# Embedding lookup, pairwise field dot products and a three-layer MLP

A Trainium2 kernel in raw Bass, and a series of changes to it. Each change is traced through the code, then its result is given.

Four tiles of 128 samples pass through the kernel. Most embedding rows are gathered by GpSimd and transposed by PE (`turn`); the fields in `FOUND` are looked up on chip by multiplying a table, split into `high` and `low`, with one-hot `marks` that DVE and ACT build (`find`). ACT copies both kinds of result out of a ring of PSUM banks into `rowsT`. PE then forms each sample's Gram matrix, DVE and ACT regroup it into 351 pair products, and PE runs the layers `l1`, `l2` and `l3` through the two banks of `chain`. `steps()` fixes one order that PE, DVE and ACT all walk, and counting semaphores such as `taken`, `marks_used`, `spread` and `y_ready` order the engines.

## The inputs

The reference program's inputs, by name, type and shape:

~~~text
dense_ctx: float32 [512, 16]
ids: int32 [512, 27]
tbl_0: float32 [1250, 128]
tbl_1: float32 [1000, 128]
tbl_2: float32 [1000, 128]
tbl_3: float32 [1250, 128]
tbl_4: float32 [12500, 128]
tbl_5: float32 [12500, 128]
tbl_6: float32 [1250, 128]
tbl_7: float32 [125000, 128]
tbl_8: float32 [1000, 128]
tbl_9: float32 [12500, 128]
tbl_10: float32 [1250, 128]
tbl_11: float32 [1250, 128]
tbl_12: float32 [1000, 128]
tbl_13: float32 [1250, 128]
tbl_14: float32 [12500, 128]
tbl_15: float32 [1000, 128]
tbl_16: float32 [12500, 128]
tbl_17: float32 [1000, 128]
tbl_18: float32 [1000, 128]
tbl_19: float32 [1250, 128]
tbl_20: float32 [1250, 128]
tbl_21: float32 [12500, 128]
tbl_22: float32 [1000, 128]
tbl_23: float32 [1000, 128]
tbl_24: float32 [1250, 128]
tbl_25: float32 [1000, 128]
tbl_26: float32 [12500, 128]
W_top1: float32 [367, 512]
b_top1: float32 [512]
W_top2: float32 [512, 256]
b_top2: float32 [256]
W_top3: float32 [256, 1]
~~~

## The kernel

This version passes the check below.

~~~python
from contextlib import ExitStack
import concourse.bass as bass
from concourse import mybir
F32 = mybir.dt.float32
F32R = mybir.dt.float32r
I32 = mybir.dt.int32
ALU = mybir.AluOpType
ACT = mybir.ActivationFunctionType
B, F, D = 512, 27, 128
DENSE, H1, H2 = 16, 512, 256
P = 128
STRIP = 32
BANK = 512
M1, M2 = H1 // P, H2 // P
TILES = [(b, P) for b in range(0, B, P)]
ROWS, ROWS_EACH = 1000, 8
TP = ROWS // ROWS_EACH
TP_EVEN = TP // 16 * 16
FOUND = [(1, 0), (2, 0), (8, 0), (12, 0), (15, 0), (17, 128), (18, 128), (22, 128), (23, 256), (25, 256)]
JOBS = [(s0, B - s0) for _, s0 in FOUND]
NEEDED = [len([1 for s0, _ in JOBS if s0 <= b0]) for b0, _ in TILES]
MARK_SIZE = 1024
def chunks(n):
    return 1 << (MARK_SIZE // n).bit_length() - 1
UNITS = [(j, c, c + chunks(n)) for j, (_, n) in enumerate(JOBS) for c in range(0, ROWS_EACH, chunks(n))]
HELPED = 3
BY_ACT = [u for u in UNITS if u[0] < HELPED and u[2] == ROWS_EACH]
BY_DVE = [u for u in UNITS if u not in BY_ACT]
MARK_BUFS, RAW_BUFS, SPLIT_BUFS, ROW_BUFS = 5, 3, 3, 2
def units_of(j):
    return [u for u in UNITS if u[0] == j]
def through(units, j):
    return len([u for u in units if u[0] <= j])
PLACES = [f for f in range(F) if f not in [x for x, _ in FOUND]] + [f for f, _ in FOUND[::-1]]
def place_of(j):
    return F - 1 - j
N_GATHERED = [F - n for n in NEEDED]
SLOTS = max(N_GATHERED)
AT_ID = [sum(N_GATHERED[:i]) for i in range(len(TILES))]
PER_BANK = BANK // P
GROUPS = [[range(g, min(g + PER_BANK, ng)) for g in range(0, ng, PER_BANK)] for ng in N_GATHERED]
TURN_BANKS = 2
K_STEPS = (F - 1) // 2
PAIRS = F * K_STEPS
BLOCKS = -(-(PAIRS + DENSE) // P)
PAIRS_IN = [min(P, PAIRS - c * P) for c in range(BLOCKS)]
K_IN = [min(P, PAIRS + DENSE - c * P) for c in range(BLOCKS)]
DENSE_AT = PAIRS_IN[-1]
PART_BLOCKS = [[0], list(range(1, BLOCKS))]
EARLY = P // K_STEPS + 1
WARM = 5
WARM_FIRST = 4
WARM_SECOND = 5
def steps():
    turns = [[("turn", i, g) for g in range(len(GROUPS[i]))] for i in range(len(TILES))]
    order = []
    first = NEEDED[0]
    for j in range(first):
        order += [("find", j), turns[0].pop(0)]
    order += turns[0]
    for i in range(len(TILES)):
        t = turns[i + 1] if i + 1 < len(TILES) else []
        lo, hi = NEEDED[i], NEEDED[min(i + 1, len(TILES) - 1)]
        cut = [lo + (hi - lo) * x // 3 for x in range(4)]
        f = [[("find", j) for j in range(cut[x], cut[x + 1])] for x in range(3)]
        l2 = [("l2", i - 1)] if 0 < i < len(TILES) - 1 else []
        l3 = [("l3", i - 1)] if i else []
        if i + 1 < len(TILES):
            order += [("gram", i, 0)] + t[:1] + [("gram", i, 1)] + l2 + f[0] + t[1:2] + l3
        else:
            order += [("gram", i, 0)] + l3 + [("gram", i, 1)]
        if i + 1 == len(TILES):
            order += [("warm", WARM)]
        order += [("pairs", i, 0)] + t[2:3] + [("pairs", i, 1)] + f[1]
        if i + 2 < len(TILES):
            order += t[3:4] + f[2] + t[4:] + [("l1", i)]
        else:
            order += [("l1", i)] + t[3:4] + [("l2", i)] + t[4:]
    order += [("l3", i)]
    return order
STEPS = steps()
RING = [s for s in STEPS if s[0] in ("find", "turn")]
FIRST_RING = len([s for s in STEPS[:STEPS.index(("gram", 0, 0))] if s in RING])
TURNS = [s for s in STEPS if s[0] == "turn"]
def marks_order():
    made, used, before = 0, 0, []
    for s in STEPS:
        n = min(len(UNITS), used + MARK_BUFS)
        before.append(UNITS[made:n])
        made = max(made, n)
        if s[0] == "find":
            used += len(units_of(s[1]))
    return before
def build(nc, ids, found_ids, tables, w1, w2, small, denseT, out):
    ctx = ExitStack()
    with ctx:
        def sb(name, shape, dt=F32):
            return ctx.enter_context(nc.sbuf_tensor(name, shape, dt))
        def pb(name, shape):
            return ctx.enter_context(nc.psum_tensor(name, shape, F32))
        def sem(name):
            return ctx.enter_context(nc.semaphore(name))
        ids_sb = sb("ids_sb", [P, sum(N_GATHERED)], I32)
        rows = sb("rows", [P, ROW_BUFS, SLOTS, D])
        rowsT = sb("rowsT", [P, B * F])
        rowsT_f = rowsT[:, :].rearrange("p (b f) -> p f b", f=F)
        raw = sb("raw", [TP, RAW_BUFS, ROWS_EACH * D])
        high = sb("high", [TP, SPLIT_BUFS, ROWS_EACH * D], F32R)
        low = sb("low", [TP, SPLIT_BUFS, ROWS_EACH * D], F32R)
        fids = sb("fids", [len(FOUND), B], I32)
        fids_r = sb("fids_r", [len(FOUND), B], F32R)
        pick = sb("pick", [len(FOUND), len(FOUND), P], F32R)
        row_no_i = sb("row_no_i", [P, ROWS_EACH], I32)
        row_no = sb("row_no", [P, ROWS_EACH])
        away = sb("away", [TP, MARK_SIZE])
        marks = sb("marks", [TP, MARK_BUFS, MARK_SIZE], F32R)
        gram = sb("gram", [P, F + K_STEPS, STRIP])
        pairs = sb("pairs", [P, F, K_STEPS])
        pairs_flat = pairs[:, :, :].rearrange("p a k -> p (a k)")
        zT = sb("zT", [P, BLOCKS, B])
        w1_sb = sb("w1_sb", [P, BLOCKS, H1])
        w2_sb = sb("w2_sb", [P, M1, H2])
        small_sb = sb("small_sb", [P, M1 + M2 + M2])
        b1_sb, b2_sb, w3_sb = small_sb[:, 0:M1], small_sb[:, M1:M1 + M2], small_sb[:, M1 + M2:]
        h1T = sb("h1T", [P, M1, P])
        h2T = sb("h2T", [P, M2, P])
        y_sb = sb("y_sb", [1, B])
        ident = sb("ident", [P, P])
        turn_ps = pb("turn_ps", [P, TURN_BANKS, BANK])
        ids_ps = pb("ids_ps", [P, 2, BANK])
        gram_ps = pb("gram_ps", [P, STRIP, STRIP])
        chain = pb("chain", [P, 2, BANK])
        ids_in = sem("ids_in")
        fids_in = sem("fids_in")
        raw_in = [sem(f"raw_in{r}") for r in range(RAW_BUFS)]
        w1_in = sem("w1_in")
        w2_in = sem("w2_in")
        small_in = sem("small_in")
        dense_in = sem("dense_in")
        ident_zero = sem("ident_zero")
        ident_ready = sem("ident_ready")
        row_no_made = sem("row_no_made")
        row_no_ready = sem("row_no_ready")
        gram_cleared = sem("gram_cleared")
        pick_ready = sem("pick_ready")
        fids_ready = sem("fids_ready")
        row_in = [[sem(f"row_in{r}_{s}") for s in range(SLOTS)] for r in range(ROW_BUFS)]
        high_ready = sem("high_ready")
        low_ready = sem("low_ready")
        spread = sem("spread")
        marked = sem("marked")
        marked_too = sem("marked_too")
        away_ready = sem("away_ready")
        marks_used = sem("marks_used")
        turned = sem("turned")
        taken = sem("taken")
        products = sem("products")
        regrouped = sem("regrouped")
        repeated = sem("repeated")
        early_ready = sem("early_ready")
        late_ready = sem("late_ready")
        paired = sem("paired")
        z_ready = sem("z_ready")
        l1_done = sem("l1_done")
        h1_ready = sem("h1_ready")
        l2_done = sem("l2_done")
        h2_ready = sem("h2_ready")
        l3_done = sem("l3_done")
        y_ready = sem("y_ready")
        out_done = sem("out_done")
        def ring_bank(step):
            e = RING.index(step)
            if e < FIRST_RING and e % (TURN_BANKS + 2) >= TURN_BANKS:
                at = (e % (TURN_BANKS + 2) - TURN_BANKS) * STRIP // 2
                return gram_ps[:, at:at + STRIP // 2, :].rearrange("p g j -> p (g j)")
            return turn_ps[:, e % (TURN_BANKS + 2 if e < FIRST_RING else TURN_BANKS), :]
        def mark_of(unit, c):
            n = JOBS[unit[0]][1]
            return marks[:, UNITS.index(unit) % MARK_BUFS, (c - unit[1]) * n:(c - unit[1] + 1) * n]
        def marks_of(unit):
            j, c0, c1 = unit
            return marks[:, UNITS.index(unit) % MARK_BUFS, 0:(c1 - c0) * JOBS[j][1]].rearrange(
                "p (c b) -> p c b", c=c1 - c0)
        def window(n, a0, a1):
            flat = gram[0:n, :, :].rearrange("p j i -> p (j i)")
            start = flat[:, (a0 + 1) * STRIP + a0:]
            return bass.AP(start.tensor, start.offset,
                           [list(start.ap[0]), [STRIP + 1, a1 - a0], [STRIP, K_STEPS]])
        block = ctx.enter_context(nc.Block())
        @block.sync
        def _(sp):
            sp.dma_start(ids_sb[:, :], ids).then_inc(ids_in, 16)
            sp.dma_start(fids[:, :], found_ids).then_inc(fids_in, 16)
            for k, (f, _) in enumerate(FOUND):
                if k >= RAW_BUFS:
                    sp.wait_ge(low_ready, k - RAW_BUFS + 1)
                whole = tables[f].rearrange("(p r) d -> p (r d)", r=ROWS_EACH)
                for p0, p1 in ((0, TP_EVEN), (TP_EVEN, TP)):
                    sp.dma_start(raw[p0:p1, k % RAW_BUFS, :], whole[p0:p1, :]).then_inc(raw_in[k % RAW_BUFS], 16)
                if k == 1:
                    sp.dma_start(small_sb[:, :], small).then_inc(small_in, 16)
            sp.dma_start(zT[DENSE_AT:DENSE_AT + DENSE, BLOCKS - 1, :], denseT).then_inc(dense_in, 16)
            for c in range(BLOCKS):
                sp.dma_start(w1_sb[0:K_IN[c], c, :], w1[c * P:c * P + K_IN[c], :]).then_inc(w1_in, 16)
            sp.dma_start(w2_sb[:, :, :], w2.rearrange("(m p) n -> p m n", p=P)).then_inc(w2_in, 16)
            sp.wait_ge(y_ready, len(TILES))
            sp.dma_start(out, y_sb[:, :]).then_inc(out_done, 16)
            sp.wait_ge(out_done, 16)
        @block.gpsimd
        def _(pool):
            nc.gpsimd.memset(ident[:, :], 0.0).then_inc(ident_zero, 1)
            pool.wait_ge(ident_zero, 1)
            nc.gpsimd.affine_select(out=ident[:, :], in_=ident[:, :], compare_op=ALU.not_equal, fill=1.0,
                                    base=0, pattern=[[-1, P]], channel_multiplier=1).then_inc(ident_ready, 1)
            nc.gpsimd.iota(row_no_i[:, :], pattern=[[1, ROWS_EACH]], base=0,
                           channel_multiplier=ROWS_EACH).then_inc(row_no_made, 1)
            for i, (_, n) in enumerate(TILES):
                if i == 0:
                    pool.wait_ge(ids_in, 16)
                for s in range(N_GATHERED[i]):
                    if i >= ROW_BUFS and s % PER_BANK == 0:
                        pool.wait_ge(turned, TURNS.index(("turn", i - ROW_BUFS, s // PER_BANK)) + 1)
                    nc.gpsimd.indirect_dma_start(
                        out=rows[0:n, i % ROW_BUFS, s, :], out_offset=None, in_=tables[PLACES[s]],
                        in_offset=bass.IndirectOffsetOnAxis(ap=ids_sb[0:n, AT_ID[i] + s:AT_ID[i] + s + 1], axis=0),
                    ).then_inc(row_in[i % ROW_BUFS][s], 16)
        @block.tensor
        def _(pe):
            def use_ring(step):
                e = RING.index(step)
                banks = TURN_BANKS + 2 if e < FIRST_RING else TURN_BANKS
                if e >= banks:
                    pe.wait_ge(taken, e - banks + 1)
                return ring_bank(step)
            def spread_ids(j):
                b0, n = JOBS[j]
                if j < HELPED:
                    if j >= 2:
                        pe.wait_ge(away_ready, j - 1)
                    nc.tensor.matmul(chain[:, j % 2, 0:n], pick[:, j, :], fids_r[:, b0:b0 + n],
                                     start=True, stop=True)
                if j >= 2:
                    pe.wait_ge(marked, through(BY_DVE, j - 2))
                nc.tensor.matmul(ids_ps[:, j % 2, 0:n], pick[:, j, :], fids_r[:, b0:b0 + n],
                                 start=True, stop=True).then_inc(spread, 1)
            def warm(times):
                for _ in range(times):
                    nc.tensor.matmul(turn_ps[:, 0, 0:P], ident[:, :], ident[:, :], start=True, stop=True)
            pe.wait_ge(ident_ready, 1)
            warm(WARM_FIRST)
            pe.wait_ge(fids_ready, 1)
            pe.wait_ge(pick_ready, 1)
            spread_ids(0)
            spread_ids(1)
            warm(WARM_SECOND)
            pe.wait_ge(gram_cleared, 1)
            in_ring = 0
            for step in STEPS:
                kind, i = step[:2]
                in_ring += kind in ("find", "turn")
                if kind == "find":
                    _, n = JOBS[i]
                    bank = use_ring(step)
                    pe.wait_ge(low_ready, i + 1)
                    for unit in units_of(i):
                        _, c0, c1 = unit
                        if c1 == ROWS_EACH and i + 2 < len(JOBS):
                            spread_ids(i + 2)
                        if unit in BY_ACT:
                            pe.wait_ge(marked_too, BY_ACT.index(unit) + 1)
                        else:
                            pe.wait_ge(marked, BY_DVE.index(unit) + 1)
                        for c in range(c0, c1):
                            for part in (high, low):
                                last = nc.tensor.matmul(
                                    bank[:, 0:n], part[:, i % SPLIT_BUFS, c * D:(c + 1) * D], mark_of(unit, c),
                                    start=c == 0 and part is high, stop=c == ROWS_EACH - 1 and part is low)
                        last.then_inc(marks_used, 1)
                elif kind == "turn":
                    n = TILES[i][1]
                    bank = use_ring(step)
                    for m, s in enumerate(GROUPS[i][step[2]]):
                        pe.wait_ge(row_in[i % ROW_BUFS][s], 16 * (i // ROW_BUFS + 1))
                        last = nc.tensor.transpose(bank[:, m * n:(m + 1) * n],
                                                   rows[0:n, i % ROW_BUFS, s, :], ident[0:n, 0:n])
                    last.then_inc(turned, 1)
                elif kind == "gram":
                    b0, n = TILES[i]
                    half = step[2]
                    if half == 0:
                        pe.wait_ge(taken, in_ring)
                        if i >= 1:
                            pe.wait_ge(regrouped, i)
                    for g in range(half * STRIP // 2, (half + 1) * STRIP // 2):
                        for s in range(n // STRIP):
                            at = (b0 + s * STRIP + g) * F
                            places = rowsT[:, at:at + F]
                            last = nc.tensor.matmul(gram_ps[s * STRIP:s * STRIP + F, g, 0:F], places, places,
                                                    start=True, stop=True)
                    if half == 1:
                        last.then_inc(products, 1)
                elif kind == "pairs":
                    n = TILES[i][1]
                    if step[2] == 0:
                        pe.wait_ge(early_ready, i + 1)
                        if i >= 1:
                            pe.wait_ge(y_ready, i)
                    else:
                        pe.wait_ge(late_ready, i + 1)
                    for c in PART_BLOCKS[step[2]]:
                        last = nc.tensor.transpose(chain[0:PAIRS_IN[c], step[2], c * P:c * P + n],
                                                   pairs_flat[0:n, c * P:c * P + PAIRS_IN[c]],
                                                   ident[0:n, 0:n])
                    last.then_inc(paired, 1)
                elif kind == "l1":
                    b0, n = TILES[i]
                    if i == 0:
                        pe.wait_ge(w1_in, 16 * BLOCKS)
                        pe.wait_ge(dense_in, 16)
                    for m in range(M1):
                        if m >= 2:
                            pe.wait_ge(h1_ready, M1 * i + m - 1)
                        for c in range(BLOCKS):
                            if m == 0 and c < 2:
                                pe.wait_ge(z_ready, 2 * i + c + 1)
                            last = nc.tensor.matmul(chain[:, m % 2, m * P:m * P + n],
                                                    w1_sb[0:K_IN[c], c, m * P:(m + 1) * P],
                                                    zT[0:K_IN[c], c, b0:b0 + n],
                                                    start=c == 0, stop=c == BLOCKS - 1)
                        last.then_inc(l1_done, 1)
                elif kind == "l2":
                    n = TILES[i][1]
                    if i == 0:
                        pe.wait_ge(w2_in, 16)
                    pe.wait_ge(h1_ready, M1 * i + M1 - 1)
                    for m in range(M2):
                        for c in range(M1):
                            if m == 0 and c == M1 - 1:
                                pe.wait_ge(h1_ready, M1 * i + M1)
                            last = nc.tensor.matmul(chain[:, m % 2, m * P:m * P + n],
                                                    w2_sb[:, c, m * P:(m + 1) * P], h1T[:, c, 0:n],
                                                    start=c == 0, stop=c == M1 - 1)
                        last.then_inc(l2_done, 1)
                elif kind == "warm":
                    warm(i)
                elif kind == "l3":
                    n = TILES[i][1]
                    for c in range(M2):
                        pe.wait_ge(h2_ready, M2 * i + c + 1)
                        last = nc.tensor.matmul(chain[0:1, 0, 0:n], w3_sb[:, c:c + 1], h2T[:, c, 0:n],
                                                start=c == 0, stop=c == M2 - 1)
                    last.then_inc(l3_done, 1)
        @block.vector
        def _(dve):
            nc.vector.memset(gram_ps[:, :, :], 0.0).then_inc(gram_cleared, 1)
            dve.wait_ge(ident_ready, 1)
            nc.vector.tensor_copy(pick[:, :, :], ident[0:len(FOUND), 0:len(FOUND)].rearrange("p (k o) -> p k o", o=1)
                                  .to_broadcast([len(FOUND), len(FOUND), P])).then_inc(pick_ready, 1)
            dve.wait_ge(row_no_made, 1)
            nc.vector.tensor_copy(row_no[:, :], row_no_i[:, :]).then_inc(row_no_ready, 1)
            dve.wait_ge(fids_in, 16)
            nc.vector.tensor_copy(fids_r[:, :], fids[:, :]).then_inc(fids_ready, 1)
            dve.wait_ge(row_no_ready, 1)
            def mark(unit):
                j, c0, c1 = unit
                n = JOBS[j][1]
                u = UNITS.index(unit)
                if c0 == 0:
                    dve.wait_ge(spread, j + 1)
                if u >= MARK_BUFS:
                    dve.wait_ge(marks_used, u - MARK_BUFS + 1)
                which = row_no[0:TP, c0:c1].rearrange("p (c o) -> p c o", o=1)
                index = ids_ps[0:TP, j % 2, 0:n].rearrange("p (o b) -> p o b", o=1)
                nc.vector.tensor_tensor(marks_of(unit), index.to_broadcast([TP, c1 - c0, n]),
                                        which.to_broadcast([TP, c1 - c0, n]), ALU.is_equal).then_inc(marked, 1)
                if c0 == 0:
                    dve.wait_ge(high_ready, j + 1)
                    nc.vector.tensor_tensor(low[:, j % SPLIT_BUFS, :], raw[:, j % RAW_BUFS, :],
                                            high[:, j % SPLIT_BUFS, :].bitcast(F32),
                                            ALU.subtract).then_inc(low_ready, 1)
            for (kind, i, *more), units in zip(STEPS, marks_order()):
                for unit in units:
                    if unit in BY_DVE:
                        mark(unit)
                if kind == "gram" and more[0] == 1:
                    n = TILES[i][1]
                    dve.wait_ge(products, i + 1)
                    if i >= 1:
                        dve.wait_ge(late_ready, i)
                    nc.vector.transpose(gram[0:n, 0:F, :], gram_ps[0:n, :, 0:F].rearrange("p s j -> p j s"),
                                        ).then_inc(regrouped, 1)
                    dve.wait_ge(regrouped, i + 1)
                    if i >= 1:
                        dve.wait_ge(paired, 2 * i)
                    nc.vector.tensor_copy(pairs[0:n, 0:EARLY, :], window(n, 0, EARLY)).then_inc(early_ready, 1)
                elif kind == "pairs":
                    b0, n = TILES[i]
                    dve.wait_ge(paired, 2 * i + more[0] + 1)
                    for c in PART_BLOCKS[more[0]]:
                        last = nc.vector.tensor_copy(zT[0:PAIRS_IN[c], c, b0:b0 + n],
                                                     chain[0:PAIRS_IN[c], more[0], c * P:c * P + n])
                    last.then_inc(z_ready, 1)
        @block.scalar
        def _(act):
            def split(k):
                act.wait_ge(raw_in[k % RAW_BUFS], 32 * (k // RAW_BUFS + 1))
                if k >= SPLIT_BUFS:
                    act.wait_ge(marks_used, through(UNITS, k - SPLIT_BUFS))
                nc.scalar.copy(high[:, k % SPLIT_BUFS, :], raw[:, k % RAW_BUFS, :]).then_inc(high_ready, 1)
            def mark(unit):
                j, c0, c1 = unit
                n = JOBS[j][1]
                u = UNITS.index(unit)
                if j == 0:
                    act.wait_ge(row_no_ready, 1)
                act.wait_ge(spread, j + 1)
                if j >= 1:
                    act.wait_ge(marked_too, j)
                for c in range(c0, c1):
                    last = nc.scalar.activation(away[:, (c - c0) * n:(c - c0 + 1) * n], chain[0:TP, j % 2, 0:n],
                                                ACT.Abs, bias=row_no[0:TP, c:c + 1], scale=-1.0)
                last.then_inc(away_ready, 1)
                act.wait_ge(away_ready, j + 1)
                if u >= MARK_BUFS:
                    act.wait_ge(marks_used, u - MARK_BUFS + 1)
                nc.scalar.activation(marks[:, u % MARK_BUFS, 0:(c1 - c0) * n], away[:, 0:(c1 - c0) * n], ACT.Relu,
                                     bias=1.0, scale=-1.0).then_inc(marked_too, 1)
            split(0)
            turns = 0
            for step, units in zip(STEPS, marks_order()):
                kind, i = step[:2]
                for unit in units:
                    if unit[1] == 0 and unit[0] + 1 < len(JOBS):
                        split(unit[0] + 1)
                    if unit in BY_ACT:
                        mark(unit)
                if kind == "find":
                    b0, n = JOBS[i]
                    act.wait_ge(marks_used, through(UNITS, i))
                    nc.scalar.copy(rowsT_f[:, place_of(i), b0:b0 + n],
                                   ring_bank(step)[:, 0:n]).then_inc(taken, 1)
                elif kind == "turn":
                    b0, n = TILES[i]
                    group = GROUPS[i][step[2]]
                    turns += 1
                    act.wait_ge(turned, turns)
                    src = ring_bank(step)[:, 0:len(group) * n]
                    nc.scalar.copy(rowsT_f[:, group[0]:group[-1] + 1, b0:b0 + n],
                                   src.rearrange("p (f b) -> p f b", b=n)).then_inc(taken, 1)
                elif kind == "gram" and step[2] == 1:
                    n = TILES[i][1]
                    act.wait_ge(regrouped, i + 1)
                    nc.scalar.copy(gram[0:n, F:F + K_STEPS, K_STEPS:F],
                                   gram[0:n, 0:K_STEPS, K_STEPS:F]).then_inc(repeated, 1)
                    act.wait_ge(repeated, i + 1)
                    nc.scalar.copy(pairs[0:n, EARLY:F, :], window(n, EARLY, F)).then_inc(late_ready, 1)
                elif kind == "l1":
                    n = TILES[i][1]
                    if i == 0:
                        act.wait_ge(small_in, 16)
                    for m in range(M1):
                        act.wait_ge(l1_done, M1 * i + m + 1)
                        nc.scalar.activation(h1T[:, m, 0:n], chain[:, m % 2, m * P:m * P + n], ACT.Relu,
                                             bias=b1_sb[:, m:m + 1]).then_inc(h1_ready, 1)
                elif kind == "l2":
                    n = TILES[i][1]
                    for m in range(M2):
                        act.wait_ge(l2_done, M2 * i + m + 1)
                        nc.scalar.activation(h2T[:, m, 0:n], chain[:, m % 2, m * P:m * P + n], ACT.Relu,
                                             bias=b2_sb[:, m:m + 1]).then_inc(h2_ready, 1)
                elif kind == "l3":
                    b0, n = TILES[i]
                    act.wait_ge(l3_done, i + 1)
                    nc.scalar.copy(y_sb[0:1, b0:b0 + n], chain[0:1, 0, 0:n]).then_inc(y_ready, 1)
def kernel(**inputs):
    import concourse.bacc as bacc
    import numpy as np
    from concourse.bass_utils import run_bass_kernel_spmd
    order = []
    for a in range(F):
        for k in range(1, K_STEPS + 1):
            low, high = sorted((PLACES[a], PLACES[(a + k) % F]))
            order.append(high * (high - 1) // 2 + low)
    order += range(PAIRS, PAIRS + DENSE)
    ids = np.asarray(inputs["ids"])
    w1 = np.asarray(inputs["W_top1"])
    b1, b2, w3 = (np.asarray(inputs[n]) for n in ("b_top1", "b_top2", "W_top3"))
    arrays = {
        "ids": np.concatenate([ids[b0:b0 + n, PLACES[:ng]] for (b0, n), ng in zip(TILES, N_GATHERED)], axis=1),
        "found_ids": np.ascontiguousarray(ids[:, [f for f, _ in FOUND]].T),
        **{f"tbl_{f}": np.asarray(inputs[f"tbl_{f}"]) for f in range(F)},
        "w1": np.ascontiguousarray(w1[order]),
        "w2": np.asarray(inputs["W_top2"]),
        "small": np.concatenate([x.reshape(-1, P).T for x in (b1, b2, w3)], axis=1),
        "denseT": np.ascontiguousarray(np.asarray(inputs["dense_ctx"]).T),
    }
    nc = bacc.Bacc("TRN2", target_bir_lowering=False, num_devices=1)
    at = {n: nc.dram_tensor(n, a.shape, mybir.dt.from_np(a.dtype), kind="ExternalInput").ap()
          for n, a in arrays.items()}
    out = nc.dram_tensor("y", (1, B), F32, kind="ExternalOutput").ap()
    build(nc, at["ids"], at["found_ids"], [at[f"tbl_{f}"] for f in range(F)],
          at["w1"], at["w2"], at["small"], at["denseT"], out)
    result = run_bass_kernel_spmd(nc, [arrays], core_ids=[0])
    return result.results[0]["y"].reshape(B, 1)
~~~

## The check

Each version is built for the chip and then run in the instruction-level simulator with its race detector on. The run must end, and the outputs must be finite and agree with the reference within bounds. A version can fail by a data race (a PSUM bank conflict among them), a semaphore race, a deadlock, NaN or inf, wrong values, a read of memory that it has not written, or a refusal by the build. The simulator fills memory that was never written with NaN and refuses most reads of bytes that still belong to an earlier tile.

## Change 1, to the kernel above

~~~diff
--- before.py
+++ after.py
@@ -66,12 +66,12 @@
         l2 = [("l2", i - 1)] if 0 < i < len(TILES) - 1 else []
         l3 = [("l3", i - 1)] if i else []
         if i + 1 < len(TILES):
-            order += [("gram", i, 0)] + t[:1] + [("gram", i, 1)] + l2 + f[0] + t[1:2] + l3
+            order += [("gram", i, 0)] + t[:1] + [("gram", i, 1)] + l2 + f[0] + l3
         else:
             order += [("gram", i, 0)] + l3 + [("gram", i, 1)]
         if i + 1 == len(TILES):
             order += [("warm", WARM)]
-        order += [("pairs", i, 0)] + t[2:3] + [("pairs", i, 1)] + f[1]
+        order += [("pairs", i, 0)] + t[1:2] + [("pairs", i, 1)] + t[2:3] + f[1]
         if i + 2 < len(TILES):
             order += t[3:4] + f[2] + t[4:] + [("l1", i)]
         else:
~~~

The change reorders steps() so that, for every tile but the last, the next tile's second turn runs between the two pairs steps and its third directly after them. Two things are to be checked: whether every turn waits through taken until the turn_ps bank it overwrites has been emptied, and whether pairs overwrites chain only after the l2 and l3 results there have been read.

`use_ring` numbers each find and turn by its position `e` in `RING`, which is filtered from `STEPS`. ACT walks the same `STEPS` and adds one to `taken` per copy. From `e` = 11 on, a step uses `turn_ps` bank `e % 2` and PE waits for `taken` >= e - 1. The Trainium skill, page "PSUM — Partial Sum Buffer", calls ScalarE's queue strict FIFO, so that count covers entries 0 to e - 2, and past the handover e - 2 is the bank's previous user. At the handover, entry 11 takes bank 1, last held by entry 9, and waits for 10; entry 12 takes bank 0, last held by entry 8, and waits for 11. Every moved turn finds its bank emptied.

For tiles 1 and 2 the order is now `l2`, `l3`, `pairs` half 0, turn, `pairs` half 1. ACT reads both `l2` results before its `l3` copy, which increments `y_ready`. Half 0 waits for `y_ready` >= i, and half 1 follows it on PE, so both banks of `chain` have been read. That copy itself waits only for `l3_done`, raised by a matmul that PE issues before `pairs`; the moved turn stands behind it on both engines, so no circle forms.

Verdict: it passes the check.

Result: the version passed the check.

## Change 2, to the kernel above

~~~diff
--- before.py
+++ after.py
@@ -16,7 +16,7 @@
 ROWS, ROWS_EACH = 1000, 8
 TP = ROWS // ROWS_EACH
 TP_EVEN = TP // 16 * 16
-FOUND = [(1, 0), (2, 0), (8, 0), (12, 0), (15, 0), (17, 128), (18, 128), (22, 128), (23, 256), (25, 256)]
+FOUND = [(1, 0), (2, 0), (8, 0), (12, 0), (15, 0), (17, 128), (18, 128), (22, 128), (23, 128), (25, 256)]
 JOBS = [(s0, B - s0) for _, s0 in FOUND]
 NEEDED = [len([1 for s0, _ in JOBS if s0 <= b0]) for b0, _ in TILES]
 MARK_SIZE = 1024
~~~

The change starts the on-chip lookup of field 23 at column 128 instead of 256, which alters JOBS, UNITS, N_GATHERED and the order built by steps(). Two things are to be checked: whether both sources together fill every place of rowsT for tile 1 before its gram, and whether each unit's waits on spread and marks_used are met by steps issued earlier.

`NEEDED` becomes [5, 9, 10, 10] and `N_GATHERED` [22, 18, 17, 17]. Tile 1's five turns fill places 0 to 17, the last group holding two slots. Finds 0 to 8 write `place_of(j)` = 26 - j, places 18 to 26, and job 8 now covers columns 128 to 511. The cuts for tile 0 are [5, 6, 7, 9], so finds 5 to 8 and all five turns precede `("gram", 1, 0)`. That step waits for `taken` >= 20, the eleven first ring steps plus these nine. All 27 places are filled.

`UNITS` has 38 entries: four for each of jobs 0 to 8, two for job 9. After find k, for k up to 7, the new units are 4k + 5 to 4k + 8. The last one needs `marks_used` >= 4k + 4, exactly what finds 0 to k supply. It opens job k + 2, whose `spread_ids(k + 2)` PE issues inside find k. For k = 7 that is unit 36 of job 9, and `spread` reaches 10. After find 8 only unit 37 remains, which needs 33 of 36 uses and no `spread` wait. Each wait is met by an earlier step.

Verdict: it passes the check.

Result: the version passed the check.

## Change 3, to the kernel above

~~~diff
--- before.py
+++ after.py
@@ -234,7 +234,7 @@
                 return ring_bank(step)
             def spread_ids(j):
                 b0, n = JOBS[j]
-                if j < HELPED:
+                if j < NEEDED[0]:
                     if j >= 2:
                         pe.wait_ge(away_ready, j - 1)
                     nc.tensor.matmul(chain[:, j % 2, 0:n], pick[:, j, :], fids_r[:, b0:b0 + n],
~~~

The change makes spread_ids write the ids into chain for the first NEEDED[0] jobs instead of the first HELPED, leaving BY_ACT as it was. Two things are to be checked: whether away_ready reaches every count that spread_ids now waits for, and whether each added matmul into chain comes after the last read of the bank it overwrites and disturbs no later reader.

`NEEDED[0]` is 5, so jobs 3 and 4 now enter the branch and wait for `away_ready` >= 2 and >= 3. `BY_ACT` still holds units 3, 7 and 11, one per job 0 to 2, so `away_ready` ends at 3. `spread_ids(4)` stands in find 2. ACT reaches unit 11 right after its copy of find 1, and that mark's `Abs` needs `spread` >= 3, from `spread_ids(2)` in find 0, and `marked_too` >= 2, its own earlier work. Job 3's wait is met by unit 7, which ACT marks after its copy of find 0 while PE asks in find 1. Both counts arrive without needing the step that waits.

Job 3 writes `chain` bank 1, last read by job 1's `Abs`, the second `away_ready`; job 4 writes bank 0, last read by job 2's, the third. Each added matmul therefore follows the last read. No `BY_ACT` unit reads what they leave. The next use of `chain` is PE's own `("pairs", 0, 0)`, and PE completes matmuls in program order, so the later transposes replace the ids before DVE, behind `paired`, reads.

Verdict: it passes the check.

Result: the version passed the check.

## Change 4, on top of change 1

~~~diff
--- before.py
+++ after.py
@@ -16,7 +16,7 @@
 ROWS, ROWS_EACH = 1000, 8
 TP = ROWS // ROWS_EACH
 TP_EVEN = TP // 16 * 16
-FOUND = [(1, 0), (2, 0), (8, 0), (12, 0), (15, 0), (17, 128), (18, 128), (22, 128), (23, 256), (25, 256)]
+FOUND = [(1, 0), (2, 0), (8, 0), (12, 0), (15, 0), (17, 128), (18, 128), (22, 128), (23, 128), (25, 256)]
 JOBS = [(s0, B - s0) for _, s0 in FOUND]
 NEEDED = [len([1 for s0, _ in JOBS if s0 <= b0]) for b0, _ in TILES]
 MARK_SIZE = 1024
@@ -80,7 +80,6 @@
     return order
 STEPS = steps()
 RING = [s for s in STEPS if s[0] in ("find", "turn")]
-FIRST_RING = len([s for s in STEPS[:STEPS.index(("gram", 0, 0))] if s in RING])
 TURNS = [s for s in STEPS if s[0] == "turn"]
 def marks_order():
     made, used, before = 0, 0, []
@@ -141,7 +140,7 @@
         ident_ready = sem("ident_ready")
         row_no_made = sem("row_no_made")
         row_no_ready = sem("row_no_ready")
-        gram_cleared = sem("gram_cleared")
+        pad_ready = sem("pad_ready")
         pick_ready = sem("pick_ready")
         fids_ready = sem("fids_ready")
         row_in = [[sem(f"row_in{r}_{s}") for s in range(SLOTS)] for r in range(ROW_BUFS)]
@@ -168,12 +167,6 @@
         l3_done = sem("l3_done")
         y_ready = sem("y_ready")
         out_done = sem("out_done")
-        def ring_bank(step):
-            e = RING.index(step)
-            if e < FIRST_RING and e % (TURN_BANKS + 2) >= TURN_BANKS:
-                at = (e % (TURN_BANKS + 2) - TURN_BANKS) * STRIP // 2
-                return gram_ps[:, at:at + STRIP // 2, :].rearrange("p g j -> p (g j)")
-            return turn_ps[:, e % (TURN_BANKS + 2 if e < FIRST_RING else TURN_BANKS), :]
         def mark_of(unit, c):
             n = JOBS[unit[0]][1]
             return marks[:, UNITS.index(unit) % MARK_BUFS, (c - unit[1]) * n:(c - unit[1] + 1) * n]
@@ -228,13 +221,12 @@
         def _(pe):
             def use_ring(step):
                 e = RING.index(step)
-                banks = TURN_BANKS + 2 if e < FIRST_RING else TURN_BANKS
-                if e >= banks:
-                    pe.wait_ge(taken, e - banks + 1)
-                return ring_bank(step)
+                if e >= TURN_BANKS:
+                    pe.wait_ge(taken, e - TURN_BANKS + 1)
+                return turn_ps[:, e % TURN_BANKS, :]
             def spread_ids(j):
                 b0, n = JOBS[j]
-                if j < HELPED:
+                if j < NEEDED[0]:
                     if j >= 2:
                         pe.wait_ge(away_ready, j - 1)
                     nc.tensor.matmul(chain[:, j % 2, 0:n], pick[:, j, :], fids_r[:, b0:b0 + n],
@@ -243,17 +235,12 @@
                     pe.wait_ge(marked, through(BY_DVE, j - 2))
                 nc.tensor.matmul(ids_ps[:, j % 2, 0:n], pick[:, j, :], fids_r[:, b0:b0 + n],
                                  start=True, stop=True).then_inc(spread, 1)
-            def warm(times):
-                for _ in range(times):
-                    nc.tensor.matmul(turn_ps[:, 0, 0:P], ident[:, :], ident[:, :], start=True, stop=True)
-            pe.wait_ge(ident_ready, 1)
-            warm(WARM_FIRST)
             pe.wait_ge(fids_ready, 1)
             pe.wait_ge(pick_ready, 1)
             spread_ids(0)
             spread_ids(1)
-            warm(WARM_SECOND)
-            pe.wait_ge(gram_cleared, 1)
+            pe.wait_ge(ident_ready, 1)
+            pe.wait_ge(pad_ready, 1)
             in_ring = 0
             for step in STEPS:
                 kind, i = step[:2]
@@ -342,7 +329,8 @@
                                                     start=c == 0, stop=c == M1 - 1)
                         last.then_inc(l2_done, 1)
                 elif kind == "warm":
-                    warm(i)
+                    for _ in range(i):
+                        nc.tensor.matmul(ids_ps[:, 0, 0:256], high[:, 0, 0:P], marks[:, 0, 0:256], start=True, stop=True)
                 elif kind == "l3":
                     n = TILES[i][1]
                     for c in range(M2):
@@ -352,7 +340,7 @@
                     last.then_inc(l3_done, 1)
         @block.vector
         def _(dve):
-            nc.vector.memset(gram_ps[:, :, :], 0.0).then_inc(gram_cleared, 1)
+            nc.vector.memset(gram_ps[:, :, :], 0.0).then_inc(pad_ready, 1)
             dve.wait_ge(ident_ready, 1)
             nc.vector.tensor_copy(pick[:, :, :], ident[0:len(FOUND), 0:len(FOUND)].rearrange("p (k o) -> p k o", o=1)
                                   .to_broadcast([len(FOUND), len(FOUND), P])).then_inc(pick_ready, 1)
@@ -438,13 +426,13 @@
                     b0, n = JOBS[i]
                     act.wait_ge(marks_used, through(UNITS, i))
                     nc.scalar.copy(rowsT_f[:, place_of(i), b0:b0 + n],
-                                   ring_bank(step)[:, 0:n]).then_inc(taken, 1)
+                                   turn_ps[:, RING.index(step) % TURN_BANKS, 0:n]).then_inc(taken, 1)
                 elif kind == "turn":
                     b0, n = TILES[i]
                     group = GROUPS[i][step[2]]
                     turns += 1
                     act.wait_ge(turned, turns)
-                    src = ring_bank(step)[:, 0:len(group) * n]
+                    src = turn_ps[:, RING.index(step) % TURN_BANKS, 0:len(group) * n]
                     nc.scalar.copy(rowsT_f[:, group[0]:group[-1] + 1, b0:b0 + n],
                                    src.rearrange("p (f b) -> p f b", b=n)).then_inc(taken, 1)
                 elif kind == "gram" and step[2] == 1:
~~~

The change moves field 23's start to column 128, confines the ring to turn_ps, extends the chain copy in spread_ids to NEEDED[0] jobs, and replaces the warm matmuls with late ones into ids_ps. Two things are to be checked: whether away_ready reaches every count spread_ids awaits, and whether warm reads only written, settled parts of high and marks and overwrites ids_ps after its last read.

`BY_ACT` is still units 3, 7 and 11, so `away_ready` reaches 3, while `spread_ids` waits for 1, 2 and 3 in finds 0, 1 and 2. The ring now has two banks: entry `e` waits for `taken` >= e - 1, the copy of the bank's previous holder. Find 2 is entry 4 and needs three copies, ending with find 1's. ACT marks unit 11 straight after that copy, needing from PE only `spread` >= 3 from find 0 and `marks_used` >= 7, which finds 0 and 1 supply. The third count therefore needs nothing from find 2, where PE waits for it.

The late warm matmuls read `high[:, 0, 0:P]` and `marks[:, 0, 0:256]`. Slot 0 of `high` was last written for job 9, and find 9 waited for `low_ready` >= 10, which DVE raises after `high_ready` >= 10. Of the 38 units, 35 is the last in mark slot 0; it wrote 768 columns, and find 8 waited for its `marked`. Nothing writes either slot afterwards. Bank 0 of `ids_ps` was last read by DVE for job 8, all of whose units find 8 awaited. Both finds precede `warm` on PE, so inputs are settled and the bank is free.

Verdict: it passes the check.

Result: the version passed the check.

## Change 5, to the kernel above

~~~diff
--- before.py
+++ after.py
@@ -16,7 +16,7 @@
 ROWS, ROWS_EACH = 1000, 8
 TP = ROWS // ROWS_EACH
 TP_EVEN = TP // 16 * 16
-FOUND = [(1, 0), (2, 0), (8, 0), (12, 0), (15, 0), (17, 128), (18, 128), (22, 128), (23, 256), (25, 256)]
+FOUND = [(1, 0), (2, 0), (8, 0), (12, 0), (15, 128), (17, 128), (18, 128), (22, 128), (23, 256)]
 JOBS = [(s0, B - s0) for _, s0 in FOUND]
 NEEDED = [len([1 for s0, _ in JOBS if s0 <= b0]) for b0, _ in TILES]
 MARK_SIZE = 1024
~~~

The change gathers field 25 for all tiles and starts the lookup of field 15 at column 128, leaving nine jobs and up to 23 gathered slots. Two things are to be checked: whether PLACES, ids_sb and place_of assign every field of every tile to one place of rowsT, and whether ring_bank and use_ring hand over safely from four banks to two at the new FIRST_RING.

`FOUND` has nine entries, so `PLACES` is 18 other fields, 25 among them, followed by the nine reversed. `place_of(j)` = 26 - j therefore still names field `FOUND[j]`. `NEEDED` is [4, 8, 9, 9] and `N_GATHERED` [23, 19, 18, 18]: tile 0 gathers places 0 to 22 and finds 23 to 26, tile 1 splits at 19, tiles 2 and 3 at 18. Field 15 sits at place 22, gathered for tile 0 only, and its find starts at column 128. `AT_ID` = [0, 23, 42, 60] matches the concatenated `ids` of 78 columns. Every place has one source.

Four finds and six turns precede `("gram", 0, 0)`, so `FIRST_RING` is 10. Entries 8 and 9 end the four-bank part in `turn_ps` banks 0 and 1; entries 6 and 7 are the last in the halves of `gram_ps`. The first gram waits for `taken` >= 10, so all four banks are emptied before it writes `gram_ps`. Entry 10 then takes bank 0 after `taken` >= 9, and entry 11 takes bank 1 after `taken` >= 10, which covers holders 8 and 9. ACT picks its bank by the same `ring_bank`, so reader and writer agree.

Verdict: it passes the check.

Result: the version passed the check.

## Change 6, on top of change 5

~~~diff
--- before.py
+++ after.py
@@ -26,7 +26,8 @@
 HELPED = 3
 BY_ACT = [u for u in UNITS if u[0] < HELPED and u[2] == ROWS_EACH]
 BY_DVE = [u for u in UNITS if u not in BY_ACT]
-MARK_BUFS, RAW_BUFS, SPLIT_BUFS, ROW_BUFS = 5, 3, 3, 2
+MB = 8
+MARK_BUFS, RAW_BUFS, SPLIT_BUFS, ROW_BUFS = MB, 3, 3, 2
 def units_of(j):
     return [u for u in UNITS if u[0] == j]
 def through(units, j):
@@ -48,6 +49,7 @@
 DENSE_AT = PAIRS_IN[-1]
 PART_BLOCKS = [[0], list(range(1, BLOCKS))]
 EARLY = P // K_STEPS + 1
+WARM_ROWS = 6
 WARM = 5
 WARM_FIRST = 4
 WARM_SECOND = 5
@@ -57,7 +59,7 @@
     first = NEEDED[0]
     for j in range(first):
         order += [("find", j), turns[0].pop(0)]
-    order += turns[0]
+    order += turns[0][:-1] + turns[0][-1:]
     for i in range(len(TILES)):
         t = turns[i + 1] if i + 1 < len(TILES) else []
         lo, hi = NEEDED[i], NEEDED[min(i + 1, len(TILES) - 1)]
@@ -81,6 +83,7 @@
 STEPS = steps()
 RING = [s for s in STEPS if s[0] in ("find", "turn")]
 FIRST_RING = len([s for s in STEPS[:STEPS.index(("gram", 0, 0))] if s in RING])
+LAST_FIRST_TURN = ("turn", 0, len(GROUPS[0]) - 1)
 TURNS = [s for s in STEPS if s[0] == "turn"]
 def marks_order():
     made, used, before = 0, 0, []
@@ -243,16 +246,16 @@
                     pe.wait_ge(marked, through(BY_DVE, j - 2))
                 nc.tensor.matmul(ids_ps[:, j % 2, 0:n], pick[:, j, :], fids_r[:, b0:b0 + n],
                                  start=True, stop=True).then_inc(spread, 1)
-            def warm(times):
+            def warm(times, bank):
                 for _ in range(times):
-                    nc.tensor.matmul(turn_ps[:, 0, 0:P], ident[:, :], ident[:, :], start=True, stop=True)
+                    nc.tensor.matmul(bank[:, 0:P], ident[:, :], ident[:, :], start=True, stop=True)
             pe.wait_ge(ident_ready, 1)
-            warm(WARM_FIRST)
+            warm(WARM_FIRST, turn_ps[:, 0, :])
             pe.wait_ge(fids_ready, 1)
             pe.wait_ge(pick_ready, 1)
             spread_ids(0)
             spread_ids(1)
-            warm(WARM_SECOND)
+            warm(WARM_SECOND, turn_ps[:, 0, :])
             pe.wait_ge(gram_cleared, 1)
             in_ring = 0
             for step in STEPS:
@@ -279,6 +282,8 @@
                 elif kind == "turn":
                     n = TILES[i][1]
                     bank = use_ring(step)
+                    if step == LAST_FIRST_TURN:
+                        warm(WARM_ROWS, bank)
                     for m, s in enumerate(GROUPS[i][step[2]]):
                         pe.wait_ge(row_in[i % ROW_BUFS][s], 16 * (i // ROW_BUFS + 1))
                         last = nc.tensor.transpose(bank[:, m * n:(m + 1) * n],
@@ -342,7 +347,7 @@
                                                     start=c == 0, stop=c == M1 - 1)
                         last.then_inc(l2_done, 1)
                 elif kind == "warm":
-                    warm(i)
+                    warm(i, turn_ps[:, 0, :])
                 elif kind == "l3":
                     n = TILES[i][1]
                     for c in range(M2):
~~~

The change raises MARK_BUFS to eight, passes warm its bank, and adds WARM_ROWS warm matmuls before the transposes of LAST_FIRST_TURN. Two things are to be checked: whether marks and splits issued further ahead wait only on spread, marks_used and high_ready counts that earlier steps supply, and whether the bank given to warm is already emptied and its contents fully replaced before ACT reads them.

With eight buffers, units 0 to 7 come before find 0 and need no `marks_used`. Their `spread` counts 1 and 2 are issued ahead of the loop, and `split(0)` and `split(1)` supply `high_ready` for both jobs. After find k the new units are those of job k + 2. The last needs at most `marks_used` >= 4k + 4, which finds 0 to k supply, and `spread` >= k + 3 comes from find k itself. `split(k + 3)` needs the uses of jobs 0 to k, also done; `high_ready` >= k + 3 comes from the split issued one job earlier. Job 8's two units, 32 and 33, follow find 6. Every wait looks backward.

`LAST_FIRST_TURN` is `("turn", 0, 5)`, ring entry 9 of ten, in `turn_ps` bank 1. `use_ring` has waited for `taken` >= 6, so entry 5, the bank's previous holder, has been copied out. The warm matmuls fill columns 0 to 127; the three transposes for slots 20 to 22 then write columns 0 to 383, the range ACT copies. PE's PSUM writes land in issue order and `turned` is raised by the last transpose, so ACT reads only transposed rows.

Verdict: it passes the check.

Result: the version passed the check.
